# A change to a kernel

A Trainium2 kernel in Tile for eight cores. Each change is traced through the code before it is run; then its result is given, and at the end why.

## The inputs

From the reference program:

~~~python
kernel_name = 'mk_xattn_ffn_d1_seqx_r4_86066b'
~~~

The reference program's inputs, by name, type and shape, before any split over the cores:

~~~text
x: bfloat16 [4, 512, 512]
ctx_1024: bfloat16 [4, 512, 256]
L0_xattn_Wq: bfloat16 [128, 256]
L0_xattn_bq: bfloat16 [128]
L0_xattn_Wk: bfloat16 [128, 256]
L0_xattn_bk: bfloat16 [128]
L0_ffn_w1: bfloat16 [2048, 512]
L0_ffn_b1: bfloat16 [2048]
L0_ffn_w2: bfloat16 [512, 2048]
L0_ffn_b2: bfloat16 [512]
~~~

## The kernel

This version passes the check below.

~~~python
from concourse import bass, mybir
from concourse.libnrt import PhysicalAddress, get_dma_mask_from_physical, logical_to_physical_core_id
from concourse.masks import make_identity
ALL = ("core_a", "core_b", "hbm")
BF = mybir.dt.bfloat16
F32 = mybir.dt.float32
ALU = mybir.AluOpType
ACTF = mybir.ActivationFunctionType
AX = mybir.AxisListType
ENG = mybir.EngineType
EPS = 1e-5
def input_shard_spec():
    return {
        "x": (("core_a", "core_b"), "hbm", None),
        "ctx_1024": (("core_a", "core_b"), None, None),
        "L0_ffn_w1": (ALL, None),
        "L0_ffn_w2": (None, ALL),
    }
def peer_phys(arm, rank):
    return logical_to_physical_core_id(arm.logical - arm.logical % 8 + rank, arm.node_id_4, trn_type="TRN2")
def route(arm, rank):
    phys = peer_phys(arm, rank)
    pa = PhysicalAddress.from_phys(phys, node_id=arm.node_id_4)
    return dict(pid=pa.pnc, routing_id=pa.rid, dma_engine_mask=get_dma_mask_from_physical(int(arm) % 128, phys))
def kernel(tc, ins, outs):
    nc = tc.nc
    G = [list(range(8))]
    x, ctx = ins["x"], ins["ctx_1024"]
    wq, wk = ins["L0_xattn_Wq"], ins["L0_xattn_Wk"]
    bq = ins["L0_xattn_bq"]
    w1, w2, b1, b2 = ins["L0_ffn_w1"], ins["L0_ffn_w2"], ins["L0_ffn_b1"], ins["L0_ffn_b2"]
    out = outs[0].rearrange("b s d -> (b s) d").rearrange("(r t p) d -> t p r d", t=2, p=128)
    V, A, P, T = nc.vector, nc.scalar, nc.gpsimd, nc.tensor
    CH = [(0, 0, 256), (0, 256, 512), (1, 0, 256), (1, 256, 512)]
    PARTS = [(0, 0, 128), (1, 0, 128), (2, 0, 32), (2, 32, 80), (2, 80, 128)]
    PARTS += [(3, 0, 32), (3, 32, 80), (3, 80, 128)]
    with tc.sbuf_pool(name="sb", bufs=1) as sb, tc.psum_pool(name="ps", bufs=1) as psp, tc.manual_schedule():
        def bank(i, dt=F32):
            return psp.tile([128, 512 if dt == F32 else 1024], dt, name=f"bank{i}", tag=f"bank{i}")
        def S(shape, dt, name):
            return sb.tile(shape, dt, name=name)
        c_sb, wqk = S([128, 4, 256], BF, "c_sb"), S([128, 2, 256], BF, "wqk")
        w1_sb, w2_sb, x_sb = S([128, 2, 512], BF, "w1_sb"), S([128, 4, 256], BF, "w2_sb"), S([128, 2, 512], BF, "x_sb")
        brow, bqs, b2_sb = S([16, 128], BF, "brow"), S([128, 1], BF, "bqs"), S([128, 512], BF, "b2_sb")
        zw = S([128, 128], BF, "zw")
        ident, nident = S([128, 128], BF, "ident"), S([128, 128], BF, "nident")
        scl = S([128, 128], F32, "scl")
        half = S([128, 2], F32, "half")
        tiny = S([128, 2], F32, "tiny")
        asum = [S([128, 1], F32, f"asum{w}") for w in range(2)]
        asall = [S([128, 8, 1], F32, f"asall{w}") for w in range(2)]
        W1h = [S([128, 8, 256], BF, f"W1h_{i}") for i in range(2)]
        W1 = [None, S([128, 8, 512], BF, "W1_1")]
        W2 = [S([128, 8, 512], BF, f"W2_{j}") for j in range(2)]
        rT = [S([128, 4, 128], BF, f"rT{m}") for m in range(2)]
        yo = S([128, 512], BF, "yo")
        ys = [S([128, 8, b - a], BF, f"ys{i}") for i, (t, a, b) in enumerate(CH)]
        cv = ctx[0].rearrange("(t p) c -> p t c", p=128)
        A.dma_start(out=c_sb[:, 2:4, :], in_=cv[:, 2:4, :])
        nc.sync.dma_start(out=c_sb[:, 0:2, :], in_=cv[:, 0:2, :])
        A.dma_start(out=wqk[:, 1, :], in_=wk[:, :])
        nc.sync.dma_start(out=wqk[:, 0, :], in_=wq[:, :])
        xv = x[0].rearrange("(t p) d -> p t d", p=128)
        nc.sync.dma_start(out=x_sb[:, 0, :], in_=xv[:, 0, :])
        nc.sync.dma_start(out=w1_sb[:], in_=w1.rearrange("(j p) d -> p j d", p=128))
        nc.sync.dma_start(out=x_sb[:, 1, :], in_=xv[:, 1, :])
        nc.sync.dma_start(out=w2_sb[:], in_=w2.rearrange("(o p) f -> p o f", p=128))
        V.memset(zw[:], 0.0)
        V.memset(tiny[:], 0.0)
        make_identity(nc, ident[:])
        P.dma_start(out=bqs[:], in_=bq.rearrange("(p o) -> p o", o=1))
        nel = 2048 * 512
        P.dma_start(out=brow[:], in_=b1.rearrange("(t p) -> t p", p=128))
        V.memset(scl[:], 0.5 / nel)
        V.memset(half[:], -0.5)
        V.tensor_scalar(out=nident[:], in0=ident[:], scalar1=-1.0, scalar2=None, op0=ALU.mult)
        A.activation(out=tiny[:, 1:2], in_=tiny[:, 0:1], func=ACTF.Exp)
        misc = bank(7)
        hp0 = bank(6)
        warm = hp0[:, 0:128]
        wkp, b1p = misc[:, 128:130], misc[:, 144:160]
        thp = [misc[:, 160:168], misc[:, 168:176]]
        def heat(n):
            for _ in range(n):
                T.matmul(warm, lhsT=zw[:], rhs=zw[:], start=True, stop=True)
        def tr(dst, src):
            T.transpose(out=dst, in_=src, identity=ident[:])
        with tc.collective(
            replica_groups=G,
            shared_outs=[t[:] for t in (*asall, *W1h, W1[1], *W2, *rT, *ys)],
            sems=11 + len(PARTS),
        ) as cc:
            s = cc.sems
            pat = "R p f -> S p R f"
            heat(19)
            ct = S([128, 2, 512], BF, "ct")
            def ctrans(h):
                ctp = bank(4 * h, BF)
                ctv = ctp[:, 0:512].rearrange("p (c n) -> p c n", c=2)
                for c in range(2):
                    for t in range(2):
                        tr(ctv[:, c, t * 128 : (t + 1) * 128], c_sb[:, 2 * h + t, c * 128 : (c + 1) * 128])
                V.tensor_copy(out=ct[:, :, h * 256 : h * 256 + 256], in_=ctv)
            ctrans(0)
            ctrans(1)
            mp, up = [bank(1), bank(2)], [bank(3), None]
            msb = [S([128, 256], BF, f"msb{c}") for c in range(2)]
            for c in range(2):
                T.matmul(
                    mp[c][:, 0:256], lhsT=wqk[:, 0, c * 128 : (c + 1) * 128], rhs=wqk[:, 1, :], start=True, stop=True
                )
                A.copy(out=msb[c][:], in_=mp[c][:, 0:256])
            for c in range(2):
                T.matmul(
                    wkp[:, c : c + 1], lhsT=wqk[:, 1, c * 128 : (c + 1) * 128], rhs=bqs[:], start=True, stop=True
                )
            wkb = S([128, 2], F32, "wkb")
            V.tensor_copy(out=wkb[:], in_=wkp)
            heat(3)
            st = S([128, 2, 2, 6], F32, "st")
            mvx = S([128, 2, 2], F32, "mvx")
            V.bn_stats(out=st[:, 0, 0, :], in_=x_sb[:, 0, :])
            up[1] = bank(4)
            for arm in tc.SwitchCoreId([ENG.PE], n=128):
                h = arm.logical % 2
                for m in range(2):
                    for c in range(2):
                        for e_ in range(2):
                            T.matmul(
                                up[m][:, e_ * 128 : (e_ + 1) * 128], lhsT=msb[c][:, e_ * 128 : (e_ + 1) * 128],
                                rhs=ct[:, c, (2 * h + m) * 128 : (2 * h + m + 1) * 128], start=(c == 0 and e_ == 0), stop=(c == 1),
                                skip_group_check=True,
                            )
            junk = S([128, 1024], BF, "junk")
            def abs_sum(w, src):
                A.activation(out=junk[:], in_=src, func=ACTF.Abs, accum_out=asum[w][:])
            def exchange_sums(w):
                cc.remote_dma_broadcast_einops(asall[w][:], asum[w][:], remote_sem=s[w], repeat=pat)
                cc.wait_inc(s[w], 16, acquire=[asall[w][:]])
            uT = S([128, 2, 2, 128], BF, "uT")
            for m in range(2):
                V.tensor_tensor(
                    out=uT[:, m], in0=up[m][:, 0:256].rearrange("p (e q) -> p e q", e=2),
                    in1=wkb[:].rearrange("p (e o) -> p e o", o=1).broadcast_to([128, 2, 128]), op=ALU.add,
                )
            V.bn_stats(out=st[:, 1, 0, :], in_=x_sb[:, 1, 0:256])
            abs_sum(0, w1_sb[:].rearrange("p j d -> p (j d)"))
            exchange_sums(0)
            P.dma_start(out=b2_sb[:], in_=b2.rearrange("(o p) -> o p", o=1).broadcast_to([128, 512]))
            abs_sum(1, w2_sb[:].rearrange("p o f -> p (o f)"))
            exchange_sums(1)
            e = [bank(0), bank(1)]
            for m in range(2):
                for c in range(2):
                    T.matmul(e[m][:], lhsT=uT[:, m, c, :], rhs=ct[:, c, :], start=(c == 0), stop=(c == 1))
            xtp = bank(5, BF)
            xT = S([128, 4, 256], BF, "xT")
            for n in range(4):
                for t in range(2):
                    tr(xtp[:, n * 256 + t * 128 : n * 256 + (t + 1) * 128], x_sb[:, t, n * 128 : (n + 1) * 128])
            nmax, ssum, rsum = S([128, 2], F32, "nmax"), S([128, 2], F32, "ssum"), S([128, 2], F32, "rsum")
            pe_ = [S([128, 512], BF, f"pe{m}") for m in range(2)]
            pn = [S([128, 512], BF, f"pn{m}") for m in range(2)]
            pT = [S([128, 4, 128], BF, f"pT{m}") for m in range(2)]
            for m in range(2):
                V.tensor_reduce(out=nmax[:, m : m + 1], in_=e[m][:], axis=AX.X, op=ALU.max, negate=True)
                A.activation(
                    out=pe_[m][:], in_=e[m][:], func=ACTF.Exp, bias=nmax[:, m : m + 1], scale=1.0,
                    accum_out=ssum[:, m : m + 1],
                )
            A.copy(out=xT[:].rearrange("p n l -> p (n l)"), in_=xtp[:])
            V.bn_stats(out=st[:, 1, 1, :], in_=x_sb[:, 1, 256:512])
            T.matmul(b1p, lhsT=brow[:], rhs=ident[0:16, 0:16], start=True, stop=True)
            b1T = S([128, 16], F32, "b1T")
            r2p = bank(4, BF)
            for j in range(2):
                for o in range(4):
                    tr(r2p[:, (j * 4 + o) * 128 : (j * 4 + o + 1) * 128], w2_sb[:, o, j * 128 : (j + 1) * 128])
            r2T = S([128, 1024], BF, "r2T")
            A.activation(out=tiny[:, 1:2], in_=scl[:, 0:1], func=ACTF.Sqrt)
            T.matmul(thp[0], lhsT=scl[:], rhs=asall[0][:].rearrange("p r c -> p (r c)"), start=True, stop=True)
            heat(9)
            th = [S([128, 1], F32, f"th{w}") for w in range(2)]
            trs = [S([128, 1], F32, f"trs{w}") for w in range(2)]
            def scale_p(m):
                V.tensor_scalar(out=pn[m][:], in0=pe_[m][:], scalar1=rsum[:, m : m + 1], scalar2=None, op0=ALU.mult)
            def ptrans(m):
                ptp = bank(2 + m, BF)
                for n in range(4):
                    tr(ptp[:, n * 128 : (n + 1) * 128], pn[m][:, n * 128 : (n + 1) * 128])
                V.tensor_copy(out=pT[m][:].rearrange("p n m -> p (n m)"), in_=ptp[:, 0:512])
            gl = [[[S([128, 512], BF, f"gl{w}{i}{j}") for j in range(2)] for i in range(2)] for w in range(2)]
            q = [[S([128, 512], BF, f"q{w}_{j}") for j in range(2)] for w in range(2)]
            raw = [w1_sb[:].rearrange("p j d -> p (j d)"), w2_sb[:].rearrange("p o f -> p (o f)")]
            def qgt(w, j):
                c = slice(j * 512, j * 512 + 512)
                V.tensor_scalar(out=gl[w][0][j][:], in0=raw[w][:, c], scalar1=th[w][:], scalar2=None, op0=ALU.is_gt)
            def qlt(w, j):
                c = slice(j * 512, j * 512 + 512)
                V.tensor_scalar(
                    out=gl[w][1][j][:], in0=raw[w][:, c], scalar1=-1.0, scalar2=th[w][:], op0=ALU.mult, op1=ALU.is_gt
                )
            def qtrans(w, j, b, ks=(0, 1, 2, 3)):
                qp = bank(b)
                for k in ks:
                    for i, idn in enumerate((ident, nident)):
                        T.matmul(
                            qp[:, k * 128 : (k + 1) * 128], lhsT=gl[w][i][j][:, k * 128 : (k + 1) * 128], rhs=idn[:],
                            start=(i == 0), stop=(i == 1),
                        )
                return qp
            def wsend(dst, src, sem):
                cc.remote_dma_broadcast_einops(dst[:], src[:], remote_sem=sem, repeat=pat)
                cc.wait_inc(sem, 16, acquire=[dst[:]])
            vx, rx, sx = S([128, 2], F32, "vx"), S([128, 2], F32, "rx"), S([128, 2], F32, "sx")
            ex, nb = S([128, 2], F32, "ex"), S([128, 2], F32, "nb")
            V.reciprocal(out=rsum[:, 0:1], in_=ssum[:, 0:1])
            V.bn_aggr(out=mvx[:, 0, :], in_=st[:, 0, 0])
            scale_p(0)
            V.bn_aggr(out=mvx[:, 1, :], in_=st[:, 1])
            V.tensor_reduce(out=trs[0][:], in_=thp[0], axis=AX.X, op=ALU.add)
            V.reciprocal(out=rsum[:, 1:2], in_=ssum[:, 1:2])
            V.tensor_scalar(out=vx[:], in0=mvx[:, :, 1], scalar1=EPS, scalar2=None, op0=ALU.add)
            V.tensor_scalar(out=th[0][:], in0=trs[0][:], scalar1=0.5e-8, scalar2=None, op0=ALU.max)
            scale_p(1)
            P.tensor_tensor(out=rx[:], in0=vx[:], in1=half[:], op=ALU.pow)
            ptrans(0)
            T.matmul(thp[1], lhsT=scl[:], rhs=asall[1][:].rearrange("p r c -> p (r c)"), start=True, stop=True)
            heat(2)
            qgt(0, 0)
            ptrans(1)
            V.tensor_tensor(out=sx[:], in0=vx[:], in1=rx[:], op=ALU.mult)
            for arm in tc.SwitchCoreId([ENG.Pool]):
                me = arm.logical % 8
                for m in range(2):
                    cc.remote_dma(rT[m][:], pT[m][:], remote_sem=s[6 + m], local_sem=s[8], **route(arm, me ^ 1))
            for m in range(2):
                cc.wait_inc(s[6 + m], 16, acquire=[rT[m][:]])
            xs = [S([128, 512], BF, f"xs{t}") for t in range(2)]
            def scale_x(eng, t):
                eng.tensor_scalar(out=xs[t][:], in0=x_sb[:, t, :], scalar1=sx[:, t : t + 1], scalar2=None, op0=ALU.mult)
            qlt(0, 0)
            scale_x(V, 0)
            scale_x(P, 1)
            qgt(0, 1)
            qlt(0, 1)
            V.tensor_reduce(out=trs[1][:], in_=thp[1], axis=AX.X, op=ALU.add)
            V.tensor_scalar(out=ex[:], in0=vx[:], scalar1=EPS, scalar2=None, op0=ALU.mult)
            def qsend1(i):
                qp = qtrans(0, 0, 5, (2 * i, 2 * i + 1))
                c = slice(i * 256, i * 256 + 256)
                A.copy(out=q[0][0][:, c], in_=qp[:, c])
                wsend(W1h[i], q[0][0][:, c], s[9 + i])
            z = [[bank(0), bank(2)], [bank(1), bank(3)]]
            stz = S([128, 2, 2, 6], F32, "stz")
            mvz, rz = S([128, 2, 2], F32, "mvz"), S([128, 2], F32, "rz")
            zc = [[S([128, 256], BF, f"zc{t}{m}") for m in range(2)] for t in range(2)]
            dz = [S([128, 128], BF, f"dz{t}") for t in range(2)]
            xnT = [S([128, 128], BF, f"xnT{k}") for k in range(2)]
            xn2 = [S([128, 2, 128], BF, f"xn2_{i}") for i in range(3)]
            def xk(t, k):
                return xnT[k][:] if 2 * t + k // 2 == 0 else xn2[2 * t + k // 2 - 1][:, k % 2, :]
            def mcols(ap, m):
                return ap.rearrange("p (h g c) -> p h g c", h=2, g=2)[:, :, m, :]
            def zv(t, m):
                return z[t][m][:, 0:256].rearrange("p (h c) -> p h c", h=2)
            def zmm(h, src, t, m, start, stop=False):
                for n in range(4):
                    T.matmul(
                        zv(t, m)[:, h], lhsT=xT[:, n, t * 128 : (t + 1) * 128], rhs=src[m][:, n, :],
                        start=(start and n == 0), stop=(stop and n == 3), skip_group_check=True,
                    )
            def zown(parts):
                for arm in tc.SwitchCoreId([ENG.PE], n=128):
                    for t, m in parts:
                        zmm(arm.logical % 2, pT, t, m, True)
            def zskip(t, m, stop=False):
                T.matmul(
                    zv(t, m), lhsT=ident[:], rhs=mcols(xs[t][:], m), start=False, stop=stop, skip_group_check=True
                )
            def zpeer(t, m):
                for arm in tc.SwitchCoreId([ENG.PE], n=128):
                    zmm(1 - arm.logical % 2, rT, t, m, False, True)
            def bnz(t, m):
                V.bn_stats(out=stz[:, t, m, :], in_=z[t][m][:, 0:256])
            def ln_head(t):
                V.bn_aggr(out=mvz[:, t, :], in_=stz[:, t])
                V.tensor_tensor(out=rz[:, t : t + 1], in0=mvz[:, t, 1:2], in1=ex[:, t : t + 1], op=ALU.add)
                V.reciprocal(out=rz[:, t : t + 1], in_=rz[:, t : t + 1])
            def center(t, m, on_dve=False):
                o = zc[t][m][:].rearrange("p (h c) -> p h c", h=2)
                if on_dve:
                    V.tensor_scalar(
                        out=o, in0=zv(t, m), scalar1=mvz[:, t, 0:1], scalar2=-1.0, op0=ALU.subtract, op1=ALU.mult
                    )
                else:
                    A.activation(out=o, in_=zv(t, m), func=ACTF.Identity, bias=mvz[:, t, 0:1], scale=-1.0)
            def ln_diag(t):
                A.activation(out=dz[t][:], in_=ident[:], func=ACTF.Sqrt, scale=rz[:, t : t + 1])
            def xmm(dst, t, k):
                T.matmul(
                    dst, lhsT=zc[t][k % 2][:, k // 2 * 128 : (k // 2 + 1) * 128], rhs=dz[t][:], start=True, stop=True
                )
            def xpair(t, i, b, copy):
                tp = bank(b)
                for k in (2 * i, 2 * i + 1):
                    xmm(tp[:, k % 2 * 128 : (k % 2 + 1) * 128], t, k)
                copy(out=xn2[2 * t + i - 1][:].rearrange("p k l -> p (k l)"), in_=tp[:, 0:256])
            zown(((0, 0), (1, 0), (0, 1)))
            qsend1(0)
            A.copy(out=r2T[:], in_=r2p[:])
            for arm in tc.SwitchCoreId([ENG.PE], n=128):
                zmm(1 - arm.logical % 2, rT, 0, 0, False)
                zskip(0, 0, True)
                zskip(0, 1)
                zmm(1 - arm.logical % 2, rT, 0, 1, False, True)
            bnz(0, 0)
            V.tensor_copy(out=b1T[:], in_=b1p)
            qsend1(1)
            bnz(0, 1)
            qp1 = qtrans(0, 1, 7)
            zskip(1, 0)
            zpeer(1, 0)
            zown(((1, 1),))
            zskip(1, 1)
            ln_head(0)
            center(0, 0)
            ln_diag(0)
            center(0, 1, True)
            bnz(1, 0)
            raw[1] = r2T[:]
            V.tensor_scalar(out=th[1][:], in0=trs[1][:], scalar1=0.5e-8, scalar2=None, op0=ALU.max)
            V.tensor_tensor(out=nb[:], in0=mvx[:, :, 0], in1=rx[:], op=ALU.mult)
            A.copy(out=q[0][1][:], in_=qp1[:])
            wsend(W1[1], q[0][1], s[3])
            for k, copy in enumerate((A.copy, V.tensor_copy)):
                tp = bank(4 + k)
                xmm(tp[:, 0:128], 0, k)
                copy(out=xnT[k][:], in_=tp[:, 0:128])
            zpeer(1, 1)
            xpair(0, 1, 7, A.copy)
            bnz(1, 1)
            ln_head(1)
            center(1, 0)
            ln_diag(1)
            center(1, 1, True)
            A.activation(out=tiny[:, 1:2], in_=tiny[:, 0:1], func=ACTF.Gelu)
            hT = S([128, 2, 16, 128], BF, "hT")
            def w1t(j, r, k):
                if j == 0:
                    return W1h[k // 2][:, r, k % 2 * 128 : (k % 2 + 1) * 128]
                return W1[1][:, r, k * 128 : (k + 1) * 128]
            def mm1(t, j, gs, banks, split=False, between=None):
                hp = [hp0 if b == "hp0" else bank(b) for b in banks]
                for ks in ((0, 1), (2, 3)) if split else ((0, 1, 2, 3),):
                    for i, g in enumerate(gs):
                        for r in range(4):
                            if between is not None and ks == (2, 3) and i == 1 and r == 0:
                                between()
                            for k in ks:
                                T.matmul(
                                    hp[i][:, r * 128 : (r + 1) * 128], lhsT=w1t(j, g * 4 + r, k),
                                    rhs=xk(t, k), start=(k == 0 and (r == 0 or not split)), stop=(k == 3),
                                    skip_group_check=True,
                                )
                for i, g in enumerate(gs):
                    for q_ in range(4):
                        r = g * 4 + q_
                        A.activation(
                            out=hT[:, t, j * 8 + r, :], in_=hp[i][:, q_ * 128 : (q_ + 1) * 128], func=ACTF.Gelu,
                            bias=b1T[:, r * 2 + j : r * 2 + j + 1], scale=-1.0,
                        )
            def mm2(c, j):
                t, a, b = CH[c]
                for i in range(2) if c == 3 else (None,):
                    c0, c1 = ((a, a + 192), (a + 192, b))[i] if c == 3 else (a, b)
                    o = (y[3][i] if c == 3 else y[c])[:, 0 : c1 - c0]
                    for r in range(8):
                        T.matmul(
                            o, lhsT=hT[:, t, j * 8 + r, :], rhs=W2[j][:, r, c0:c1],
                            start=(j == 0 and r == 0), stop=(j == 1 and r == 7),
                        )
                    if c == 3 and j == 1:
                        V.tensor_add(out=yo[:, c0:c1], in0=o, in1=x1b[:, t, c0:c1])
            def addy(c):
                t, a, b = CH[c]
                V.tensor_add(out=yo[:, a:b] if t else ys[c][:, 0], in0=y[c][:, 0 : b - a], in1=x1b[:, t, a:b])
            def emit(parts):
                for arm in tc.SwitchCoreId([ENG.Pool, ENG.SP, ENG.Activation]):
                    me = arm.logical % 8
                    for i in parts:
                        c, p0, p1 = PARTS[i]
                        t, a, b = CH[c]
                        if me:
                            cc.remote_dma(ys[c][p0:p1, me], yo[p0:p1, a:b] if t else ys[c][p0:p1, 0], remote_sem=s[11 + i], **route(arm, 0))
                        else:
                            n = sum(
                                get_dma_mask_from_physical(peer_phys(arm, r), int(arm) % 128).bit_count()
                                for r in range(1, 8)
                            )
                            cc.wait_inc(s[11 + i], n, acquire=[ys[c][p0:p1, 1:8]])
                            nc.sync.dma_start(out=out[t][p0:p1, t:, a:b], in_=ys[c][p0:p1, t:])
                    if not me and t:
                        P.dma_start(out=out[1][:, 0, :], in_=yo[:])
            def qsend2(j):
                V.tensor_sub(out=q[1][j][:], in0=gl[1][0][j][:], in1=gl[1][1][j][:])
                wsend(W2[j], q[1][j], s[4 + j])
            def second_tile():
                qgt(1, 0)
                qlt(1, 0)
                xpair(1, 0, 4, V.tensor_copy)
                xpair(1, 1, 7, V.tensor_copy)
            mm1(0, 0, (0, 1), ("hp0", 5), split=True, between=second_tile)
            qsend2(0)
            qgt(1, 1)
            qlt(1, 1)
            qsend2(1)
            mm1(1, 0, (0,), (4,), split=True)
            mm1(1, 0, (1,), (7,))
            seen = [t[:] for t in (*asall, *rT, *W1h, W1[1], *W2)]
            cc.wait_inc(s[8], 32, acquire_for_writing=[pT[0][:], pT[1][:]], block_collective=True)
            x1b = S([128, 2, 512], F32, "x1b")
            b2m = S([128, 2, 512], F32, "b2m")
            for t in range(2):
                V.tensor_scalar(
                    out=b2m[:, t, :], in0=b2_sb[:], scalar1=nb[:, t : t + 1], scalar2=None, op0=ALU.subtract
                )
                for m in range(2):
                    V.scalar_tensor_tensor(
                        out=mcols(x1b[:, t, :], m), in0=zv(t, m), scalar=rx[:, t : t + 1],
                        in1=mcols(b2m[:, t, :], m), op0=ALU.mult, op1=ALU.add,
                    )
            mm1(0, 1, (0,), (6,))
            mm1(0, 1, (1,), (5,))
            y = [bank(0), bank(2)]
            mm1(1, 1, (0,), (4,))
            mm2(0, 0)
            mm2(1, 0)
            mm2(0, 1)
            addy(0)
            mm2(1, 1)
            addy(1)
            mm1(1, 1, (1,), (7,))
            nc.sync.keepalive_nop([nc.sync.lower_ap(t) for t in seen])
            emit((0, 1))
            y += [bank(1), (bank(3), bank(6))]
            mm2(2, 0)
            mm2(2, 1)
            addy(2)
            mm2(3, 0)
            mm2(3, 1)
            emit(range(2, len(PARTS)))
            nc.sync.keepalive_nop([nc.sync.lower_ap(ys[c][p0:p1, 1:8]) for c, p0, p1 in PARTS])
~~~

## The check

Each version is built for the chip and then run in the instruction-level simulator with its race detector on. The run must end, and the outputs must be finite and agree with the reference within bounds. A version can fail by a data race, a semaphore race, a deadlock, NaN or inf, wrong values, a read of memory that it has not written, or a refusal by the build. The simulator fills memory that was never written with NaN and refuses most reads of bytes that still belong to an earlier tile. Tile gives a tile its slot at its first write; tiles of one tag take their slots in the order in which the code first writes them, while other ready work may be reordered; a deadlock over slots is found when the kernel is built.

## Change 1, to the kernel above

~~~diff
--- before.py
+++ after.py
@@ -47,8 +47,8 @@
         scl = S([128, 128], F32, "scl")
         half = S([128, 2], F32, "half")
         tiny = S([128, 2], F32, "tiny")
-        asum = [S([128, 1], F32, f"asum{w}") for w in range(2)]
-        asall = [S([128, 8, 1], F32, f"asall{w}") for w in range(2)]
+        asum = [S([128, w + 1], F32, f"asum{w}") for w in range(2)]
+        asall = [S([128, 8, w + 1], F32, f"asall{w}") for w in range(2)]
         W1h = [S([128, 8, 256], BF, f"W1h_{i}") for i in range(2)]
         W1 = [None, S([128, 8, 512], BF, "W1_1")]
         W2 = [S([128, 8, 512], BF, f"W2_{j}") for j in range(2)]
@@ -58,8 +58,8 @@
         cv = ctx[0].rearrange("(t p) c -> p t c", p=128)
         A.dma_start(out=c_sb[:, 2:4, :], in_=cv[:, 2:4, :])
         nc.sync.dma_start(out=c_sb[:, 0:2, :], in_=cv[:, 0:2, :])
-        A.dma_start(out=wqk[:, 1, :], in_=wk[:, :])
         nc.sync.dma_start(out=wqk[:, 0, :], in_=wq[:, :])
+        nc.sync.dma_start(out=wqk[:, 1, :], in_=wk[:, :])
         xv = x[0].rearrange("(t p) d -> p t d", p=128)
         nc.sync.dma_start(out=x_sb[:, 0, :], in_=xv[:, 0, :])
         nc.sync.dma_start(out=w1_sb[:], in_=w1.rearrange("(j p) d -> p j d", p=128))
@@ -79,7 +79,7 @@
         hp0 = bank(6)
         warm = hp0[:, 0:128]
         wkp, b1p = misc[:, 128:130], misc[:, 144:160]
-        thp = [misc[:, 160:168], misc[:, 168:176]]
+        thp = [misc[:, 160:168], hp0[:, 256:272]]
         def heat(n):
             for _ in range(n):
                 T.matmul(warm, lhsT=zw[:], rhs=zw[:], start=True, stop=True)
@@ -132,8 +132,8 @@
                                 skip_group_check=True,
                             )
             junk = S([128, 1024], BF, "junk")
-            def abs_sum(w, src):
-                A.activation(out=junk[:], in_=src, func=ACTF.Abs, accum_out=asum[w][:])
+            def abs_sum(src, dst):
+                A.activation(out=junk[:, 0 : src.shape[1]], in_=src, func=ACTF.Abs, accum_out=dst)
             def exchange_sums(w):
                 cc.remote_dma_broadcast_einops(asall[w][:], asum[w][:], remote_sem=s[w], repeat=pat)
                 cc.wait_inc(s[w], 16, acquire=[asall[w][:]])
@@ -144,11 +144,11 @@
                     in1=wkb[:].rearrange("p (e o) -> p e o", o=1).broadcast_to([128, 2, 128]), op=ALU.add,
                 )
             V.bn_stats(out=st[:, 1, 0, :], in_=x_sb[:, 1, 0:256])
-            abs_sum(0, w1_sb[:].rearrange("p j d -> p (j d)"))
+            w2v = w2_sb[:].rearrange("p o f -> p (o f)")
+            abs_sum(w1_sb[:].rearrange("p j d -> p (j d)"), asum[0][:])
             exchange_sums(0)
             P.dma_start(out=b2_sb[:], in_=b2.rearrange("(o p) -> o p", o=1).broadcast_to([128, 512]))
-            abs_sum(1, w2_sb[:].rearrange("p o f -> p (o f)"))
-            exchange_sums(1)
+            abs_sum(w2v[:, 0:512], asum[1][:, 0:1])
             e = [bank(0), bank(1)]
             for m in range(2):
                 for c in range(2):
@@ -169,7 +169,7 @@
                     accum_out=ssum[:, m : m + 1],
                 )
             A.copy(out=xT[:].rearrange("p n l -> p (n l)"), in_=xtp[:])
-            V.bn_stats(out=st[:, 1, 1, :], in_=x_sb[:, 1, 256:512])
+            abs_sum(w2v[:, 512:1024], asum[1][:, 1:2])
             T.matmul(b1p, lhsT=brow[:], rhs=ident[0:16, 0:16], start=True, stop=True)
             b1T = S([128, 16], F32, "b1T")
             r2p = bank(4, BF)
@@ -215,20 +215,21 @@
             vx, rx, sx = S([128, 2], F32, "vx"), S([128, 2], F32, "rx"), S([128, 2], F32, "sx")
             ex, nb = S([128, 2], F32, "ex"), S([128, 2], F32, "nb")
             V.reciprocal(out=rsum[:, 0:1], in_=ssum[:, 0:1])
-            V.bn_aggr(out=mvx[:, 0, :], in_=st[:, 0, 0])
             scale_p(0)
-            V.bn_aggr(out=mvx[:, 1, :], in_=st[:, 1])
+            V.bn_stats(out=st[:, 1, 1, :], in_=x_sb[:, 1, 256:512])
             V.tensor_reduce(out=trs[0][:], in_=thp[0], axis=AX.X, op=ALU.add)
             V.reciprocal(out=rsum[:, 1:2], in_=ssum[:, 1:2])
+            scale_p(1)
+            ptrans(0)
+            V.tensor_scalar(out=th[0][:], in0=trs[0][:], scalar1=0.5e-8, scalar2=None, op0=ALU.max)
+            V.bn_aggr(out=mvx[:, 0, :], in_=st[:, 0, 0])
+            V.bn_aggr(out=mvx[:, 1, :], in_=st[:, 1])
+            heat(2)
+            ptrans(1)
             V.tensor_scalar(out=vx[:], in0=mvx[:, :, 1], scalar1=EPS, scalar2=None, op0=ALU.add)
-            V.tensor_scalar(out=th[0][:], in0=trs[0][:], scalar1=0.5e-8, scalar2=None, op0=ALU.max)
-            scale_p(1)
             P.tensor_tensor(out=rx[:], in0=vx[:], in1=half[:], op=ALU.pow)
-            ptrans(0)
-            T.matmul(thp[1], lhsT=scl[:], rhs=asall[1][:].rearrange("p r c -> p (r c)"), start=True, stop=True)
-            heat(2)
             qgt(0, 0)
-            ptrans(1)
+            qlt(0, 0)
             V.tensor_tensor(out=sx[:], in0=vx[:], in1=rx[:], op=ALU.mult)
             for arm in tc.SwitchCoreId([ENG.Pool]):
                 me = arm.logical % 8
@@ -239,12 +240,11 @@
             xs = [S([128, 512], BF, f"xs{t}") for t in range(2)]
             def scale_x(eng, t):
                 eng.tensor_scalar(out=xs[t][:], in0=x_sb[:, t, :], scalar1=sx[:, t : t + 1], scalar2=None, op0=ALU.mult)
-            qlt(0, 0)
             scale_x(V, 0)
+            exchange_sums(1)
             scale_x(P, 1)
             qgt(0, 1)
             qlt(0, 1)
-            V.tensor_reduce(out=trs[1][:], in_=thp[1], axis=AX.X, op=ALU.add)
             V.tensor_scalar(out=ex[:], in0=vx[:], scalar1=EPS, scalar2=None, op0=ALU.mult)
             def qsend1(i):
                 qp = qtrans(0, 0, 5, (2 * i, 2 * i + 1))
@@ -329,6 +329,8 @@
             center(0, 1, True)
             bnz(1, 0)
             raw[1] = r2T[:]
+            T.matmul(thp[1], lhsT=scl[:], rhs=asall[1][:].rearrange("p r c -> p (r c)"), start=True, stop=True)
+            V.tensor_reduce(out=trs[1][:], in_=thp[1], axis=AX.X, op=ALU.add)
             V.tensor_scalar(out=th[1][:], in0=trs[1][:], scalar1=0.5e-8, scalar2=None, op0=ALU.max)
             V.tensor_tensor(out=nb[:], in0=mvx[:, :, 0], in1=rx[:], op=ALU.mult)
             A.copy(out=q[0][1][:], in_=qp1[:])
~~~

### Trace

1. The hunks, in order.
 a. `asum[1]` becomes [128,2] and `asall[1]` [128,8,2]; index 0 keeps its shape.
 b. The load of `wqk[:, 1, :]` moves from the ACT queue to the SP queue.
 c. `thp[1]` moves from `misc[:, 168:176]` (bank 7) to `hp0[:, 256:272]` (bank 6).
 d. `abs_sum` takes a source and a destination; `junk` is sliced to the source's width.
 e. w2's sum is split into `w2v[:, 0:512]` → `asum[1][:, 0:1]` and `w2v[:, 512:1024]` → `asum[1][:, 1:2]`; `exchange_sums(1)` leaves this place.
 f. `bn_stats` into `st[:, 1, 1, :]` moves from before the r2 transposes to after `scale_p(0)`.
 g. The vector block is reordered: both `bn_aggr`, `vx`, `th[0]`, `scale_p(1)`, `ptrans`, `qlt(0, 0)`.
 h. `exchange_sums(1)` (semaphore `s[1]`) now follows the `rT` sends and `scale_x(V, 0)`.
 i. The `thp[1]` matmul and the `trs[1]` reduction move to just after `raw[1] = r2T[:]`.

2. Shapes of a. The broadcast pattern is "R p f -> S p R f". The source is [128,2], so p=128 and f=2; the destination is [128,8,2], so R=8 and f=2. The flattened read `asall[1][:].rearrange("p r c -> p (r c)")` has 16 columns, and `hp0[:, 256:272]` has 16. Does the count 16 in `cc.wait_inc(s[w], 16, ...)` depend on the width? The same call with the same 16 serves `asum[0]` at 4 bytes per partition, and `W1h` at 512 and `W1[1]` at 1024 bytes through `wsend`; 8 bytes lies between, so the count does not follow the payload. `shared_outs` still lists `*asall`. The growth is a few bytes per partition.

3. Hunk b. Two SP loads fill disjoint halves of `wqk`. The readers are the `mp` and `wkp` matmuls, and Tile makes each wait on the loads of what it reads. No source or destination changes.

4. Hunks d and e, legality. `src.shape[1]` is 1024 for the w1 call and 512 for each w2 call, so `junk[:, 0:1024]` and `junk[:, 0:512]` match their inputs. Slicing a rearranged access pattern is already the form of `raw[w][:, c]`. `accum_out` takes a [128,1] fp32 column, as `ssum[:, m : m + 1]` does. The three writes of `junk` are all on ACT and nothing reads it. `w2_sb` is loaded by SP before either sum.

5. Value of the w2 threshold. Column (r, 0) of `asall[1]` holds rank r's sum over elements 0 to 511 per partition, and column (r, 1) the sum over 512 to 1023. The matmul with `scl` sums over 128 partitions and scales by 0.5/nel; `tensor_reduce` over the 16 columns gives half the mean of |w2| over all ranks. The former version summed 8 columns of whole sums. The result agrees up to rounding.

6. Who writes `asum[1]` before it is sent? Column 0 is written by ACT before `e`, column 1 after `A.copy(out=xT...)`. The broadcast reads `asum[1][:]` later in program order, so it depends on both writes. Neither column is written again, so a late send still reads valid bytes.

7. Hunk c, bank 6. `hp0` also holds `warm` = columns 0:128. Every heat matmul is `start=True, stop=True`; the last two, `heat(2)`, come before the `thp[1]` matmul on TensorE. By the Trainium skill's page on PSUM, a `first_mm` clears bits over the whole bank, not data. Does that destroy an open group? The heat groups are closed and their data is never read. The `thp[1]` matmul is also a single `start=True, stop=True`, so it overwrites columns 256:272.

8. The next writer of bank 6 is `mm1(0, 0, (0, 1), ("hp0", 5), split=True, ...)`. Its writes at r=2 cover columns 256:384, over `thp[1]`. In split mode, start is true for r=0, k=0 alone: that write clears all bits of the bank, so r=1 to 3 at k=0 overwrite the stale sums instead of adding; k=1 and then ks (2,3) accumulate. Stale `thp[1]` values cannot leak into `hT`.
 Could that first write run while VectorE reads `thp[1]`? The reduction precedes `mm1` in program order and both use the same tile `hp0`, so the write waits for the read, at bank granularity. The PSUM collision is closed there.

9. Bank 7. `misc` still holds `wkp`, `b1p` and `thp[0]`. `qtrans(0, 1, 7)` takes a new tile of tag bank7 and needs `misc` released. Its readers, `wkb`, `trs[0]` and `V.tensor_copy(out=b1T[:], in_=b1p)`, all stand before that `qtrans`. Had `thp[1]` stayed in `misc`, its late access would have come after the successor's first write; the move to `hp0` prevents that.

10. Hunks f and g, reads after writes. `bn_stats` into `st[:, 1, 1]` comes before `bn_aggr(out=mvx[:, 1, :], in_=st[:, 1])`. `st[:, 0, 0]` and `st[:, 1, 0]` were written earlier. Both `mvx` rows precede `vx`, `vx` precedes `rx` on Pool, and `rx` precedes `sx`. `trs[0]` precedes `th[0]`, which precedes `qgt(0, 0)` and `qlt(0, 0)`. `rsum[:, 1:2]` precedes `scale_p(1)`, which precedes `ptrans(1)`. `ex` reads `vx` and `nb` reads `mvx` and `rx` later. None reads an unwritten byte.

11. PE order in g: transposes of `pn[0]` into bank 2, `heat(2)`, then transposes of `pn[1]` into bank 3. VectorE copies `ptp` of m=0, then `th[0]` and the aggregates, then `ptp` of m=1. No VectorE instruction ahead of a copy needs a later PE instruction. `pT` is written before the `rT` sends.

12. Hunk h, a cycle across cores? On Pool the order is `rx`, the two `rT` sends, the broadcast of `asum[1]`, then `scale_x(P, 1)` and the weight sends. Even if each `wait_inc` blocked Pool where it is written, every core issues its `rT` sends before waiting on `s[6]` and `s[7]`, and its `s[1]` broadcast before waiting on `s[1]`. The broadcast needs only ACT's sums. Every core runs the same order, so no core waits for something a peer sends after its own matching wait. `s[1]` has one use, 16 in total, so no other increment can meet the wait.

13. Hunk i, a cycle inside a core? TensorE reaches the `thp[1]` matmul after `qtrans(0, 1, 7)`, `zpeer(1, 0)`, `zown(((1, 1),))` and `zskip(1, 1)`. These need `gl[0][*][1]`, `rT`, `pT`, `xs[1]` and the released banks, all made by instructions earlier in program order. VectorE's reduction follows `bnz(1, 0)`, which waits on `zpeer(1, 0)`, already ahead on TensorE. The matmul waits for `asall[1]`, acquired far earlier. Its successors, the `xmm` calls, only run later.

14. `th[1]`: `tensor_scalar` reads `trs[1]` right after the reduction, and of its consumers `qgt(1, 0)`/`qlt(1, 0)` come inside `mm1`'s `between` and `qgt(1, 1)`/`qlt(1, 1)` later. `asall` stays in `seen` for the keepalive before `emit((0, 1))`. The reduction has a single PSUM input and an SBUF output, which VectorE allows; Pool's new work touches no PSUM.

15. Weighing. No fault was found. The riskiest new access is `thp[1]` inside `hp0`, shared with the heat matmuls and with the first `mm1`; it is closed by `start=(k == 0 and (r == 0 or not split))` and by the order of the reduction before `mm1` on the same tile. The remaining doubt is how the unseen collective code places the moved broadcast among the sends. The forecast is that the version passes.

Verdict before the run: it passes the check (chance of passing: 90 in 100).

### Result

The version passed the check.

## Why change 1 passed

A near version deadlocked:

~~~text
concourse.bass_interp.DeadlockException: Deadlock detected!
Tile bank7_5239 (needed by I-5240, InstMatmult from kernel.py::207) is waiting for a slot of tag 'bank7' (without tag= or offset=, a tile's tag is its name) of pool 'ps' (bufs=1); all of that tag's slots are held by bank7_152.
If the tiles on a line above must be live at the same time, raise bufs= for their tag or give some of them another tag.
Core 0, ins I-5241, InstMatmult from kernel.py::207 deadlocked waiting for instruction I-5240, InstMatmult from kernel.py::207 to start in instruction I-5241
[cut]
~~~

From that version to this one:

~~~diff
--- before.py
+++ after.py
@@ -80,5 +80,5 @@
         warm = hp0[:, 0:128]
         wkp, b1p = misc[:, 128:130], misc[:, 144:160]
-        thp = [misc[:, 160:168], misc[:, 168:184]]
+        thp = [misc[:, 160:168], hp0[:, 256:272]]
         def heat(n):
             for _ in range(n):
~~~

The place most likely to break was the late access to `thp[1]`. The change moves its matmul and reduction to after `raw[1] = r2T[:]`, which is after `qp1 = qtrans(0, 1, 7)` has asked for a second tile of tag `bank7`. With `bufs=1`, that tile gets its slot only once `misc` has no accesses left. `thp = [misc[:, 160:168], hp0[:, 256:272]]` keeps the late pair off `misc`, whose last reader is then `V.tensor_copy(out=b1T[:], in_=b1p)`, ahead of the `qtrans` call.

The near version had `misc[:, 168:184]` there. Its message says the new `bank7` tile waits for a slot held by `bank7_152`, which is likely `misc`; the waiting matmul is likely the first of `qtrans(0, 1, 7)`. The release of `misc` needed the `thp[1]` matmul, which stands behind that waiting matmul on TensorE.

In `hp0` the late pair precedes `mm1(0, 0, (0, 1), ("hp0", 5), split=True, between=second_tile)`, which uses the same tile. Its `start=(k == 0 and (r == 0 or not split))` clears the bits of the bank once, so the later columns overwrite the stale sums, as the Trainium skill's PSUM page states.

On a chip. No chip run of this version is shown, and a pass in the simulator leaves that open.

The trace in hindsight. The forecast was right. Step 9 decided it: it saw that a late access through `misc` would follow its successor's first write, and the near version's deadlock confirms it. Steps 7 and 8 close the reuse of `hp0`.

Step 12 holds: its "Even if each `wait_inc` blocked Pool where it is written" takes a queue wait only as the worst case. By default `cc.wait_inc` executes nothing; later accesses of `asall[1]`, such as the `thp[1]` matmul, wait. The conclusion stands. The 16 of step 2 is 8 senders adding 2 each. The pass settles step 15's doubt over the moved broadcast for the simulator only.

To carry over. When a read or write of a PSUM view is moved later under `tc.manual_schedule()`, check whether it now stands after the first write of the next tile of the same tag in a `bufs=1` pool, on the same engine; if so, one cure is to let the view live in a tile whose tag is not taken again before that access.
